# Last-step ordering of the feed-forward add and final normalisation across the vector, GpSimd and tensor queues, plus the start-up order of the weight loads on the scalar queue

A Trainium2 kernel in raw Bass, reviewed for correctness before it was run.

## The reference

~~~python
import numpy as np
import jax
import jax.numpy as jnp
def _softmax(x, axis=-1):
    return jax.nn.softmax(x, axis=axis)
def _gelu(x):
    return jax.nn.gelu(x, approximate=True)
def _silu(x):
    return jax.nn.silu(x)
def _sigmoid(x):
    return jax.nn.sigmoid(x)
def _layernorm(x, axis=-1, eps=1e-05):
    m = jnp.mean(x, axis=axis, keepdims=True)
    v = jnp.var(x, axis=axis, keepdims=True)
    return (x - m) / jnp.sqrt(v + eps)
def _scatter_add(tgt, idx, src, axis=0):
    return tgt.at[idx].add(src)
def _segment_sum(src, seg, n):
    return jax.ops.segment_sum(src, seg, n)
kernel_name = 'mk_decoder_postln_d1_seqx_r8_bf8306'
def setup_inputs(seed: int=0):
    np.random.seed(seed)
    _w = jnp.asarray
    def _rec_inputs():
        import jax
        import jax.numpy as jnp
        _rk = jax.random.key(seed)
        x = -0.000125 + 0.9999 * jax.random.normal(jax.random.fold_in(_rk, 1), (16, 128, 256), jnp.float32)
        _lenS = 128 - jax.random.randint(jax.random.fold_in(_rk, 7), (16,), 0, max(1, 128 // 4) + 1, jnp.int32)
        _lenS2 = 128 - jax.random.randint(jax.random.fold_in(_rk, 8), (16,), 0, max(1, 128 // 4) + 1, jnp.int32)
        _ctx_2048P = jax.random.normal(jax.random.fold_in(_rk, 11), (16, 16, 256), jnp.float32)
        _ctx_2048c = jax.random.dirichlet(jax.random.fold_in(_rk, 511), 0.3 * jnp.ones((16,), jnp.float32), (16, 128))
        _ctx_2048t = jnp.einsum('bsk,bkd->bsd', _ctx_2048c, _ctx_2048P)
        _ctx_2048t = _ctx_2048t * jax.lax.rsqrt(jnp.mean(jnp.square(_ctx_2048t)) + 1e-12) * 0.953939
        ctx_2048 = -0.000514642 + 1.00011 * (_ctx_2048t + 0.3 * jax.random.normal(jax.random.fold_in(_rk, 611), (16, 128, 256), jnp.float32))
        _validS = jnp.arange(128)[None, :] < _lenS[:, None]
        _validS2 = jnp.arange(128)[None, :] < _lenS2[:, None]
        _causal = jnp.tril(jnp.ones((128, 128), dtype=bool))
        mask_BxS2_bk0 = jnp.logical_not(jnp.broadcast_to(_validS2[:, :], (16, 128)))
        return (x, ctx_2048, mask_BxS2_bk0)
    x, ctx_2048, mask_BxS2_bk0 = _rec_inputs()
    def _L0_attn_setup():
        import jax, jax.numpy as jnp
        import numpy as np
        D_MODEL = 256
        N_HEADS = 16
        D_HEAD = D_MODEL // N_HEADS
        B, S = (2, 256)
        EPS = 1e-05
        def _mhsa(X, ln_g, ln_b, Wq, bq, Wk, bk, Wv, bv, Wo, bo):
            n_ctx = X.shape[-2]
            mu = jnp.mean(X, axis=-1, keepdims=True)
            var = jnp.mean(jnp.square(X - mu), axis=-1, keepdims=True)
            Xn = (X - mu) * jax.lax.rsqrt(var + EPS) * ln_g + ln_b
            def split_heads(t):
                return t.reshape(t.shape[:-1] + (N_HEADS, D_HEAD)).swapaxes(-2, -3)
            Q = split_heads(Xn @ Wq + bq)
            K = split_heads(Xn @ Wk + bk)
            V = split_heads(Xn @ Wv + bv)
            scores = jnp.einsum('bhqd,bhkd->bhqk', Q, K) / jnp.sqrt(jnp.float32(D_HEAD))
            causal = jnp.tril(jnp.ones((n_ctx, n_ctx), dtype=bool))
            scores = jnp.where(causal, scores, jnp.float32(-jnp.inf))
            A = jax.nn.softmax(scores, axis=-1)
            AV = jnp.einsum('bhqk,bhkd->bhqd', A, V)
            AV = AV.swapaxes(-2, -3).reshape(X.shape[:-1] + (D_MODEL,))
            return AV @ Wo + bo
        key = jax.random.key(seed)
        ks = jax.random.split(key, 10)
        sd = 1.0 / np.sqrt(D_MODEL)
        inp = {'X': jax.random.normal(ks[0], (B, S, D_MODEL), dtype=jnp.float32), 'ln_g': jnp.ones((D_MODEL,), jnp.float32), 'ln_b': jnp.zeros((D_MODEL,), jnp.float32), 'Wq': jax.random.uniform(ks[1], (D_MODEL, D_MODEL), jnp.float32, -sd, sd), 'bq': jax.random.uniform(ks[2], (D_MODEL,), jnp.float32, -sd, sd), 'Wk': jax.random.uniform(ks[3], (D_MODEL, D_MODEL), jnp.float32, -sd, sd), 'bk': jax.random.uniform(ks[4], (D_MODEL,), jnp.float32, -sd, sd), 'Wv': jax.random.uniform(ks[5], (D_MODEL, D_MODEL), jnp.float32, -sd, sd), 'bv': jax.random.uniform(ks[6], (D_MODEL,), jnp.float32, -sd, sd), 'Wo': jax.random.uniform(ks[7], (D_MODEL, D_MODEL), jnp.float32, -sd, sd), 'bo': jax.random.uniform(ks[8], (D_MODEL,), jnp.float32, -sd, sd)}
        return inp
    _L0_attn_all = _L0_attn_setup()
    _L0_attn_in = {k: v for k, v in _L0_attn_all.items() if k in ('ln_g', 'ln_b', 'Wq', 'bq', 'Wk', 'bk', 'Wv', 'bv', 'Wo', 'bo')}
    del _L0_attn_all
    def _L0_xattn_setup():
        import jax, jax.numpy as jnp
        import numpy as np
        H = 256
        NH = 16
        HD = H // NH
        EPS = 1e-06
        def rmsnorm(x, w, eps=EPS):
            var = jnp.mean(x * x, axis=-1, keepdims=True)
            return x * jax.lax.rsqrt(var + eps) * w
        key = jax.random.key(seed)
        ks = jax.random.split(key, 9)
        B, L, M = (4, 512, 32)
        s = 1.0 / np.sqrt(H)
        return {'hidden_states': jax.random.normal(ks[0], (B, L, H), dtype=jnp.float32), 'memory_tokens': jax.random.normal(ks[1], (B, M, H), dtype=jnp.float32), 'memory_mask': jax.random.randint(ks[2], (B, M), 0, 2).astype(bool), 'norm_w': jnp.ones((H,), dtype=jnp.float32), 'wq': jax.random.normal(ks[3], (H, H), dtype=jnp.float32) * s, 'wk': jax.random.normal(ks[4], (H, H), dtype=jnp.float32) * s, 'wv': jax.random.normal(ks[5], (H, H), dtype=jnp.float32) * s, 'wo': jax.random.normal(ks[6], (H, H), dtype=jnp.float32) * s, 'wg': jax.random.normal(ks[7], (H, H), dtype=jnp.float32) * s}
    _L0_xattn_all = _L0_xattn_setup()
    _L0_xattn_in = {k: v for k, v in _L0_xattn_all.items() if k in ('norm_w', 'wq', 'wk', 'wv', 'wo', 'wg')}
    del _L0_xattn_all
    def _L0_ffn_setup():
        import jax, jax.numpy as jnp
        import numpy as np
        NUM_EXPERTS = 8
        TOP_K = 2
        IN_DIM = 256
        BOT_DIM = 64
        BATCH, SEQ = (4, 256)
        def _gelu(x):
            return jax.nn.gelu(x, approximate=False)
        key = jax.random.key(seed)
        ks = jax.random.split(key, 8)
        scale_d = 1.0 / np.sqrt(IN_DIM)
        scale_b = 1.0 / np.sqrt(BOT_DIM)
        return {'hidden_states': jax.random.normal(ks[0], (BATCH, SEQ, IN_DIM), jnp.float32), 'gate_w': jax.random.normal(ks[1], (NUM_EXPERTS, IN_DIM), jnp.float32) * scale_d, 'wd': jax.random.normal(ks[2], (NUM_EXPERTS, BOT_DIM, IN_DIM), jnp.float32) * scale_d, 'bd': jnp.zeros((NUM_EXPERTS, BOT_DIM), jnp.float32), 'wu': jax.random.normal(ks[3], (NUM_EXPERTS, IN_DIM, BOT_DIM), jnp.float32) * scale_b * 0.02, 'bu': jnp.zeros((NUM_EXPERTS, IN_DIM), jnp.float32), 'ws_d': jax.random.normal(ks[4], (BOT_DIM, IN_DIM), jnp.float32) * scale_d, 'bs_d': jnp.zeros((BOT_DIM,), jnp.float32), 'ws_u': jax.random.normal(ks[5], (IN_DIM, BOT_DIM), jnp.float32) * scale_b * 0.02, 'bs_u': jnp.zeros((IN_DIM,), jnp.float32)}
    _L0_ffn_all = _L0_ffn_setup()
    _L0_ffn_in = {k: v for k, v in _L0_ffn_all.items() if k in ('gate_w', 'wd', 'bd', 'wu', 'bu', 'ws_d', 'bs_d', 'ws_u', 'bs_u')}
    del _L0_ffn_all
    return {'x': x, 'ctx_2048': ctx_2048, 'mask_BxS2_bk0': mask_BxS2_bk0, 'L0_attn_ln_g': _L0_attn_in['ln_g'], 'L0_attn_ln_b': _L0_attn_in['ln_b'], 'L0_attn_Wq': _L0_attn_in['Wq'], 'L0_attn_bq': _L0_attn_in['bq'], 'L0_attn_Wk': _L0_attn_in['Wk'], 'L0_attn_bk': _L0_attn_in['bk'], 'L0_attn_Wv': _L0_attn_in['Wv'], 'L0_attn_bv': _L0_attn_in['bv'], 'L0_attn_Wo': _L0_attn_in['Wo'], 'L0_attn_bo': _L0_attn_in['bo'], 'L0_xattn_norm_w': _L0_xattn_in['norm_w'], 'L0_xattn_wq': _L0_xattn_in['wq'], 'L0_xattn_wk': _L0_xattn_in['wk'], 'L0_xattn_wv': _L0_xattn_in['wv'], 'L0_xattn_wo': _L0_xattn_in['wo'], 'L0_xattn_wg': _L0_xattn_in['wg'], 'L0_ffn_gate_w': _L0_ffn_in['gate_w'], 'L0_ffn_wd': _L0_ffn_in['wd'], 'L0_ffn_bd': _L0_ffn_in['bd'], 'L0_ffn_wu': _L0_ffn_in['wu'], 'L0_ffn_bu': _L0_ffn_in['bu'], 'L0_ffn_ws_d': _L0_ffn_in['ws_d'], 'L0_ffn_bs_d': _L0_ffn_in['bs_d'], 'L0_ffn_ws_u': _L0_ffn_in['ws_u'], 'L0_ffn_bs_u': _L0_ffn_in['bs_u']}
def reference(x, ctx_2048, mask_BxS2_bk0, L0_attn_ln_g, L0_attn_ln_b, L0_attn_Wq, L0_attn_bq, L0_attn_Wk, L0_attn_bk, L0_attn_Wv, L0_attn_bv, L0_attn_Wo, L0_attn_bo, L0_xattn_norm_w, L0_xattn_wq, L0_xattn_wk, L0_xattn_wv, L0_xattn_wo, L0_xattn_wg, L0_ffn_gate_w, L0_ffn_wd, L0_ffn_bd, L0_ffn_wu, L0_ffn_bu, L0_ffn_ws_d, L0_ffn_bs_d, L0_ffn_ws_u, L0_ffn_bs_u):
    import jax
    import jax.numpy as jnp
    def _L0_attn_ref(X, ln_g, ln_b, Wq, bq, Wk, bk, Wv, bv, Wo, bo):
        import jax, jax.numpy as jnp
        import numpy as np
        D_MODEL = 256
        N_HEADS = 16
        D_HEAD = D_MODEL // N_HEADS
        B, S = (2, 256)
        EPS = 1e-05
        def _mhsa(X, ln_g, ln_b, Wq, bq, Wk, bk, Wv, bv, Wo, bo):
            n_ctx = X.shape[-2]
            mu = jnp.mean(X, axis=-1, keepdims=True)
            var = jnp.mean(jnp.square(X - mu), axis=-1, keepdims=True)
            Xn = (X - mu) * jax.lax.rsqrt(var + EPS) * ln_g + ln_b
            def split_heads(t):
                return t.reshape(t.shape[:-1] + (N_HEADS, D_HEAD)).swapaxes(-2, -3)
            Q = split_heads(Xn @ Wq + bq)
            K = split_heads(Xn @ Wk + bk)
            V = split_heads(Xn @ Wv + bv)
            scores = jnp.einsum('bhqd,bhkd->bhqk', Q, K) / jnp.sqrt(jnp.float32(D_HEAD))
            causal = jnp.tril(jnp.ones((n_ctx, n_ctx), dtype=bool))
            scores = jnp.where(causal, scores, jnp.float32(-jnp.inf))
            A = jax.nn.softmax(scores, axis=-1)
            AV = jnp.einsum('bhqk,bhkd->bhqd', A, V)
            AV = AV.swapaxes(-2, -3).reshape(X.shape[:-1] + (D_MODEL,))
            return AV @ Wo + bo
        return _mhsa(X, ln_g, ln_b, Wq, bq, Wk, bk, Wv, bv, Wo, bo)
    def _L0_xattn_ref(hidden_states, memory_tokens, memory_mask, norm_w, wq, wk, wv, wo, wg):
        import jax, jax.numpy as jnp
        import numpy as np
        H = 256
        NH = 16
        HD = H // NH
        EPS = 1e-06
        def rmsnorm(x, w, eps=EPS):
            var = jnp.mean(x * x, axis=-1, keepdims=True)
            return x * jax.lax.rsqrt(var + eps) * w
        B, L, C = hidden_states.shape
        M = memory_tokens.shape[1]
        scale = HD ** (-0.5)
        x = rmsnorm(hidden_states, norm_w)
        q = (x @ wq.T).reshape(B, L, NH, HD)
        k = (memory_tokens @ wk.T).reshape(B, M, NH, HD)
        v = (memory_tokens @ wv.T).reshape(B, M, NH, HD)
        attn = jnp.einsum('blhd,bmhd->bhlm', q, k) * scale
        attn = jnp.where(memory_mask[:, None, None, :], attn, -jnp.inf)
        attn = jax.nn.softmax(attn, axis=-1)
        attn = jnp.nan_to_num(attn, nan=0.0)
        out = jnp.einsum('bhlm,bmhd->blhd', attn, v).reshape(B, L, C)
        out = out @ wo.T
        gate = jax.nn.sigmoid(x @ wg.T)
        return gate * out
    def _L0_ffn_ref(hidden_states, gate_w, wd, bd, wu, bu, ws_d, bs_d, ws_u, bs_u):
        import jax, jax.numpy as jnp
        import numpy as np
        NUM_EXPERTS = 8
        TOP_K = 2
        IN_DIM = 256
        BOT_DIM = 64
        BATCH, SEQ = (4, 256)
        def _gelu(x):
            return jax.nn.gelu(x, approximate=False)
        B, S, D = hidden_states.shape
        x = hidden_states.reshape(-1, D)
        T = x.shape[0]
        logits = x @ gate_w.T
        probs = jax.nn.softmax(logits.astype(jnp.float32), axis=-1)
        rw, sel = jax.lax.top_k(probs, TOP_K)
        rw = rw / rw.sum(axis=-1, keepdims=True)
        rw = rw.astype(x.dtype)
        combine = jnp.zeros((T, NUM_EXPERTS), x.dtype).at[jnp.arange(T)[:, None], sel].add(rw)
        down = jnp.einsum('td,ebd->teb', x, wd) + bd[None]
        h = _gelu(down) * combine[:, :, None]
        expert_out = jnp.einsum('teb,edb->td', h, wu) + combine @ bu
        shared = _gelu(x @ ws_d.T + bs_d) @ ws_u.T + bs_u
        out = (expert_out + shared).reshape(B, S, D)
        return out
    x = _layernorm(x + _L0_attn_ref(x, L0_attn_ln_g, L0_attn_ln_b, L0_attn_Wq, L0_attn_bq, L0_attn_Wk, L0_attn_bk, L0_attn_Wv, L0_attn_bv, L0_attn_Wo, L0_attn_bo), axis=-1)
    x = _layernorm(x + _L0_xattn_ref(x, ctx_2048, mask_BxS2_bk0, L0_xattn_norm_w, L0_xattn_wq, L0_xattn_wk, L0_xattn_wv, L0_xattn_wo, L0_xattn_wg), axis=-1)
    x = _layernorm(x + _L0_ffn_ref(x, L0_ffn_gate_w, L0_ffn_wd, L0_ffn_bd, L0_ffn_wu, L0_ffn_bu, L0_ffn_ws_d, L0_ffn_bs_d, L0_ffn_ws_u, L0_ffn_bs_u), axis=-1)
    return x
_drawn_inputs = setup_inputs
def setup_inputs(seed=0):
    import zlib
    import numpy as np
    out = dict(_drawn_inputs(seed))
    spreads = {'L0_attn_ln_g': (1.0, 0.6),
     'L0_attn_ln_b': (0.0, 0.1),
     'L0_xattn_norm_w': (1.0, 0.2),
     'L0_ffn_bd': (0.0, 0.8),
     'L0_ffn_bu': (0.0, 0.1),
     'L0_ffn_bs_d': (0.0, 0.8),
     'L0_ffn_bs_u': (0.0, 0.1)}
    factors = {'L0_attn_bq': 8.0,
     'L0_attn_bk': 8.0,
     'L0_ffn_wd': 6.542,
     'L0_ffn_wu': 5.862,
     'L0_ffn_ws_d': 4.81,
     'L0_ffn_ws_u': 4.34}
    for name, (base, spread) in spreads.items():
        noise = np.random.default_rng([zlib.crc32(name.encode()), seed]).standard_normal(out[name].shape)
        drawn = base * np.exp(spread * noise) if base else spread * noise
        out[name] = jnp.asarray(drawn.astype(out[name].dtype))
    for name, factor in factors.items():
        out[name] = (out[name] * factor).astype(out[name].dtype)
    return out
~~~

## The kernel before

This version passed the check below.

Parts that the change does not touch are left out, as marked.

~~~python
import concourse.bass as bass
from concourse import mybir
from contextlib import ExitStack
F32 = mybir.dt.float32
BF16 = mybir.dt.bfloat16
U8 = mybir.dt.uint8
ALU = mybir.AluOpType
ACT = mybir.ActivationFunctionType
AX = mybir.AxisListType
NB = 16
P = 128
D = 256
KC = D // P
NH = 16
DH = D // NH
NR = 4
NE = 8
BD = 64
EC = NE * BD // P
SCALE = DH ** -0.5
BIG = -1.0e30
EPS_LN = 1e-5
EPS_RMS = 1e-6
def decoder_layer(nc, x, ctx_in, mask, cols_in, rows_in, wa_in, wo_a_in, wb_in, wdn_in, wup_in, wsu_in,
                  bsd_in, out):
    es = ExitStack()
    with es:
        def sb(name, shape, dt=F32):
            return es.enter_context(nc.sbuf_tensor(name, shape, dt))
        def sem(name):
            return es.enter_context(nc.semaphore(name))
        identf = sb("identf", [P, P])
        identb = sb("identb", [P, P], BF16)
        ones = sb("ones", [P, P])
        neg_half = sb("neg_half", [P, 2])
        causal = sb("causal", [P, P], BF16)
        head_row = sb("head_row", [P, NH, P], BF16)
# ... lines 38 to 50 left out
        bq_par = sb("bq_par", [P, KC, 2])
        bsd_col = sb("bsd_col", [BD, 1])
        rows = sb("rows", [1, 2, D])
        bvb = sb("bvb", [P, KC, P])
# ... lines 55 to 93 left out
        mv_x, mv_a, mv_b, mv_c = (sb(n, [P, 2]) for n in ("mv_x", "mv_a", "mv_b", "mv_c"))
        ve_x, ve_b, ve_c = (sb(n, [P, 1]) for n in ("ve_x", "ve_b", "ve_c"))
        ve_a, rs_a = (sb(n, [P, 2]) for n in ("ve_a", "rs_a"))
        rs_x, rs_b, rs_c = (sb(n, [P, 1]) for n in ("rs_x", "rs_b", "rs_c"))
        warm = sb("warm", [P, 1])
        lg_t = sb("lg_t", [P, P])
        lg, top8, is_largest, is_second, count, taken, chosen, side = (
# ... lines 101 to 109 left out
        S = es.enter_context(nc.psum_tensor("S", [P, NR, 2, 2, P], F32))
        G = [es.enter_context(nc.psum_tensor(f"G{i}", [P, 512], F32)) for i in range(4)]
        m_in, vec_in, wq_ld, wk_ld, wv_ld, wo_ld, wb_ld, wc_ld = (
            sem(n) for n in "m_in vec_in wq_ld wk_ld wv_ld wo_ld wb_ld wc_ld".split())
        x_ld = [sem(f"x_ld{i}") for i in range(2)]
        c_ld = [sem(f"c_ld{i}") for i in range(2)]
        out_st = [sem(f"out_st{i}") for i in range(2)]
        k_pool, k_fill, k_dve, k_mask, k_pe, k_ready = (sem(n) for n in "k_pool k_fill k_dve k_mask k_pe k_ready".split())
        (xn_ve, xn_rs, xn_ok, xbo_ok, t1_mm, t1_sb, qa_mm, ka_mm, qa_sb, ka_sb, v_mm, v_sb, sma_mm, nma_ok,
         mta_mm, mta_sb, sta_mm, ea_ok, em_ok, sa_mm, oa_mm, oa_sb, woa_mm, ya_ok, vea_ok, rsa_ok,
# ... lines 120 to 128 left out
        (ty_mm, ty_sb, dn2_mm, lgt_sb, dn1_mm, lt_mm, lg_ok, gap_ok, rth_ok, comb_ok, ct_mm, ct_sb,
         h_ok, ce_mm, hc_ok, up_mm, yc_ok, vec_ok, rsc_ok, out_ok) = (sem(n) for n in (
             "ty_mm ty_sb dn2_mm lgt_sb dn1_mm lt_mm lg_ok gap_ok rth_ok comb_ok ct_mm ct_sb "
             "h_ok ce_mm hc_ok up_mm yc_ok vec_ok rsc_ok out_ok").split())
        def wait(eng, signal, n):
            if isinstance(n, int):
# ... lines 135 to 138 left out
        def schedule(eng, step):
# ... lines 140 to 144 left out
            for s in range(NB - 2, NB + 2):
                step(s, s % 2)
        def live(s, lag):
            return not isinstance(s, int) or 0 <= s - lag < NB
        block = es.enter_context(nc.Block())
        @block.sync
        def _(sp):
# ... lines 152 to 156 left out
            sp.dma_start(vecs[:, :], cols_in).then_inc(vec_in, 16)
            for i, loaded in enumerate((wq_ld, wk_ld, wv_ld)):
                sp.dma_start(wa[:, :, i, :], wa_in[:, :, i, :]).then_inc(loaded, 16)
            load_c(0, 0)
            load_x(1, 1)
            sp.dma_start(wb[:, :, :, :], wb_in).then_inc(wb_ld, 16)
            def step(s, p):
                if not isinstance(s, int) or s + 2 < NB:
                    wait(sp, xn_ok, s + 1)
                    wait(sp, xbo_ok, s + 1)
                    load_x(s + 2, p)
                if not isinstance(s, int) or s + 1 < NB:
                    wait(sp, kb_mm, s)
                    load_c(s + 1, 1 - p)
                if live(s, 2):
                    wait(sp, out_ok, s - 1)
                    sp.dma_start(out[bass.ds(s - 2, 1), :, :].rearrange("a t d -> (a t) d"),
# ... lines 174 to 178 left out
        def _(pool):
            gp = nc.gpsimd
            gp.memset(identf[:, :], 0.0)
            gp.memset(identb[:, :], 0.0).then_inc(k_pool, 1)
            pool.wait_ge(k_pool, 1)
            gp.affine_select(out=identf[:, :], in_=identf[:, :], compare_op=ALU.not_equal, fill=1.0,
                             base=0, pattern=[[-1, P]], channel_multiplier=1)
            gp.affine_select(out=identb[:, :], in_=identb[:, :], compare_op=ALU.not_equal, fill=1.0,
                             base=0, pattern=[[-1, P]], channel_multiplier=1).then_inc(k_pool, 1)
            def patterns():
                gp.memset(causal[:, :], 0.0)
                gp.memset(head_row[:, :, :], 1.0)
                gp.memset(expert_row[:, :, :], 0.0).then_inc(k_pool, 1)
                pool.wait_ge(k_pool, 3)
                gp.affine_select(out=causal[:, :], in_=causal[:, :], compare_op=ALU.is_ge, fill=BIG,
                                 base=0, pattern=[[-1, P]], channel_multiplier=1)
                gp.affine_select(out=head_row[:, :, :], in_=head_row[:, :, :], compare_op=ALU.is_equal, fill=0.0,
                                 base=0, pattern=[[1, NH], [0, P]], channel_multiplier=-1)
                for part in range(3):
                    if part:
                        pool.wait_ge(k_pool, 3 + part)
                    last = gp.affine_select(out=expert_row[:, :, :].rearrange("e j (a b) -> e j a b", a=2),
                                            in_=expert_row[:, :, :].rearrange("e j (a b) -> e j a b", a=2),
                                            compare_op=ALU.not_equal, fill=0.5, base=NE * part,
                                            pattern=[[2, EC], [1, 2], [0, BD]], channel_multiplier=-1)
                    last.then_inc(k_pool, 1)
            def rstd(ve, rs, ve_ok, rs_ok, n):
                wait(pool, ve_ok, n)
                gp.tensor_tensor(rs[:, :], ve[:, :], neg_half[:, 0:rs.shape[1]], ALU.pow).then_inc(rs_ok, 1)
            def residual(n, p):
                wait(pool, ya_ok, n - 2)
                gp.tensor_tensor(x_bo[p][:, :], x_in[p][:, :], row_bc[:, 0, :], ALU.add).then_inc(xbo_ok, 1)
            def queries_b(n):
                wait(pool, qb_sb, n)
                for a in range(2):
                    last = gp.tensor_tensor(q_m[:, a, :, :], q_b[:, :, a, :],
                                            other[:, a:a + 1].unsqueeze(1).to_broadcast([P, KC, P]), ALU.add)
                last.then_inc(qm_ok, 1)
            pool.wait_ge(k_fill, 1)
            rstd(ve_x, rs_x, xn_ve, xn_rs, 1)
            patterns()
            def step(s, p):
                if live(s + 1, 0):
                    rstd(ve_x, rs_x, xn_ve, xn_rs, s + 2)
                if isinstance(s, int) and s == 0:
                    pool.wait_ge(k_ready, 1)
                    residual(1, 0)
                if live(s + 1, 0):
                    residual(s + 2, 1 - p)
                if live(s, 0):
                    wait(pool, ob_mm, s - 1)
                    gp.tensor_copy(cols[p][:, :], key_cols[:, bass.ds(s, 1), :].rearrange("p a c -> p (a c)")).then_inc(col_ok, 1)
                if live(s, 1) and not live(s, 0):
                    queries_b(s)
                if live(s, 2):
                    rstd(ve_b, rs_b, veb_ok, rsb_ok, s - 1)
                if live(s, 1) and live(s, 0):
                    queries_b(s)
                if live(s, 2):
                    wait(pool, x2_ok, s - 1)
                    wait(pool, yc_ok, s - 2)
                    gp.tensor_tensor(x2_b[:, :], x2[:, :], row_bc[:, 1, :], ALU.add).then_inc(x2b_ok, 1)
                if live(s, 0):
                    wait(pool, col_ok, s + 1)
                    wait(pool, ea_ok, s + 1)
                    gp.tensor_tensor(den_b[p][:, 0::2, :], den_a[:, 0::2, :],
                                     cols[p][:, 1:2].unsqueeze(1).to_broadcast([P, 2, DH]), ALU.mult).then_inc(bm_ok, 1)
                    gp.affine_select(out=e_a[:, :, :, :, :].rearrange("p r c a q -> p (r c a) q"),
                                     in_=e_a[:, :, :, :, :].rearrange("p r c a q -> p (r c a) q"),
                                     compare_op=ALU.is_ge, fill=0.0, base=0, pattern=[[0, NH], [1, P]],
                                     channel_multiplier=-1).then_inc(em_ok, 1)
                if live(s, 2):
                    rstd(ve_c, rs_c, vec_ok, rsc_ok, s - 1)
                if live(s, 0):
                    rstd(ve_a, rs_a, vea_ok, rsa_ok, s + 1)
            schedule(pool, step)
        @block.scalar
        def _(act):
            ac = nc.scalar
            act.dma_start(mask_u8[:, :], mask).then_inc(m_in, 16)
            act.dma_start(rows[:, :, :], rows_in).then_inc(wo_ld, 16)
            act.dma_start(wo_a[:, :, :], wo_a_in).then_inc(wo_ld, 16)
            act.dma_start(bsd_col[:, :], bsd_in).then_inc(wc_ld, 16)
            act.dma_start(wdn[:, :, :], wdn_in).then_inc(wc_ld, 16)
            act.dma_start(wsu[:, :], wsu_in).then_inc(wc_ld, 16)
            act.dma_start(wup[:, :, :], wup_in).then_inc(wc_ld, 16)
            act.wait_ge(k_fill, 1)
            ac.activation(warm[:, :], neg_half[:, 0:1], ACT.Exp)
            act.wait_ge(vec_in, 16)
            def first_t(s):
                wait(act, t1_mm, s + 1)
                for k in range(KC):
                    last = ac.activation(t1[:, k, :], G[2][:, k * P:(k + 1) * P], ACT.Identity,
                                         scale=g_col[:, k:k + 1], bias=b_col[:, k:k + 1])
                last.then_inc(t1_sb, 1)
            def keys_a(n):
                wait(act, ka_mm, n)
                for c in range(KC):
                    last = ac.activation(k_a[:, c, :], G[1][:, c * P:(c + 1) * P], ACT.Identity,
                                         bias=bk_col[:, c:c + 1])
                last.then_inc(ka_sb, 1)
            first_t(0)
            keys_a(1)
            def step(s, p):
                A, B, B2 = live(s, 0), live(s, 1), live(s, 2)
                def turned_maxima_b():
                    wait(act, mtb_mm, s)
                    ac.activation(nmt_b[0:NH, :], S[0:NH, 0, 0, 0, 0:64].bitcast(BF16), ACT.Copy).then_inc(mtb_sb, 1)
                if isinstance(s, int) and s == 1:
                    act.wait_ge(wc_ld, 64)
                if A or B:
                    act.wait_ge(v_mm, s + 1)
                if A:
                    wait(act, oa_mm, s)
                    last = ac.activation(v_a[:, :, 0::2, :], G[0][:, 0:256].rearrange("p (a b d) -> p a b d", b=2, d=DH), ACT.Copy)
                if B:
                    wait(act, bm_ok, s)
                    wait(act, ob_mm, s - 2)
                    last = ac.activation(v_b[1 - p][:, :, 0::2, :], G[0][:, 256:512].rearrange("p (a b d) -> p a b d", b=2, d=DH),
                                         ACT.Copy, scale=cols[1 - p][:, 0:1])
                if A or B:
                    last.then_inc(v_sb, 1)
                if B:
                    wait(act, tx_mm, s)
                    wait(act, gb_mm, s - 1)
                    for k in range(KC):
                        last = ac.activation(t2[:, 0, k, :], G[2][:, k * P:(k + 1) * P], ACT.Copy,
                                             scale=nw_col[:, k:k + 1])
                    last.then_inc(tx_sb, 1)
                    wait(act, kb_mm, s)
                    ac.activation(k_b[:, :, :].rearrange("p c t -> p (c t)"), G[0][:, 0:256], ACT.Copy).then_inc(kb_sb, 1)
                if A:
                    wait(act, mta_mm, s + 1)
                    ac.activation(nmt_a[0:NH, :], S[0:NH, 0, 0, 0, 0:64].bitcast(BF16), ACT.Copy).then_inc(mta_sb, 1)
                if live(s + 1, 0):
                    first_t(s + 1)
                if A:
                    wait(act, mk_mm, s + 1)
                    wait(act, km_ok, s - 1)
                    for a in range(2):
                        last = ac.activation(mask_t[p][:, a, :], G[2][:, 256:256 + P], ACT.Copy, scale=other[:, a:a + 1])
                    last.then_inc(mk_sb, 1)
                if B2:
                    wait(act, ty_mm, s - 1)
                    ac.activation(t2[:, 1, :, :].rearrange("p k t -> p (k t)"), G[1][:, 0:256], ACT.Copy).then_inc(ty_sb, 1)
                if B:
                    wait(act, gb_mm, s)
                    wait(act, zb_ok, s - 1)
                    ac.activation(gate[:, :], G[3][:, 0:256], ACT.Tanh, scale=0.5).then_inc(gate_ok, 1)
                if B2:
                    wait(act, dn2_mm, s - 1)
                    ac.activation(lg_t[BD:BD + NE, :], G[1][BD:BD + NE, 0:P], ACT.Copy).then_inc(lgt_sb, 1)
                    ac.activation(hs[0:BD, :], G[1][0:BD, 0:P], ACT.Gelu, bias=bsd_col[:, :])
                    wait(act, gap_ok, s - 1)
                    ac.activation(rth[:, :], gap[:, :], ACT.Tanh, scale=0.5).then_inc(rth_ok, 1)
                    if B and not A:
                        turned_maxima_b()
                    wait(act, dn1_mm, s - 1)
                    for j in range(EC):
                        last = ac.activation(h[:, j, :], G[0][:, j * P:(j + 1) * P], ACT.Gelu, bias=bd_col[:, j:j + 1])
                    last.then_inc(h_ok, 1)
                    ac.activation(warm[:, :], neg_half[:, 0:1], ACT.Exp)
                if A:
                    wait(act, sta_mm, s + 1)
                    ac.activation(e_a[:, :, :, :, :].rearrange("p r c a q -> p (r c a q)"),
                                  S[:, :, :, :, :].rearrange("p r c a q -> p (r c a q)"), ACT.Exp,
                                  scale=SCALE).then_inc(ea_ok, 1)
                if live(s + 1, 0):
                    keys_a(s + 2)
                if B and A:
                    turned_maxima_b()
                if B:
                    wait(act, stb_mm, s)
                    ac.activation(e_b[:, :, :, :, :].rearrange("p r c a q -> p (r c a q)"),
                                  S[:, :, :, :, :].rearrange("p r c a q -> p (r c a q)"), ACT.Exp,
                                  scale=SCALE, bias=cols[1 - p][:, 2:3]).then_inc(eb_ok, 1)
            schedule(act, step)
        @block.vector
        def _(dve):
# ... lines 358 to 394 left out
            def first_norm(n, p, loaded):
                dve.wait_ge(x_ld[p], loaded)
                stats(x_in[p][:, :], st_x, mv_x, ve_x, xn_ve)
                wait(dve, xn_rs, n)
                if not isinstance(n, int) or n > 1:
                    dve.wait_ge(t1_mm, n - 1)
                v.tensor_scalar(xn[:, :], x_in[p][:, :], mv_x[:, 0:1], rs_x[:, :], ALU.subtract, ALU.mult).then_inc(xn_ok, 1)
            def queries_a(n):
# ... lines 403 to 408 left out
                last.then_inc(qa_sb, 1)
            for tile, value in ((neg_half, -0.5), (ones, 1.0), (mask_add, 0.0),
                                (comb3_t, 0.0), (hs, 0.0), (nmt_a, 0.0), (nmt_b, 0.0)):
                v.memset(tile[:, :], value)
# ... lines 413 to 416 left out
            dve.drain()
            v.memset(den_a[:, 1:2, :], 0.0).then_inc(k_fill, 1)
            dve.wait_ge(k_pool, 2)
            v.reduce_sum(parity[:, :], identf[:, :].rearrange("p (r a d) -> p a r d", a=2, d=DH), axis=AX.XY)
# ... lines 421 to 446 left out
                dve.drain()
                wait(dve, rth_ok, n)
                for dst in (comb[:, :], comb3[:, 0, :]):
                    v.scalar_tensor_tensor(out=dst, in0=side[:, :], scalar=rth[:, :], in1=chosen[:, :],
                                           op0=ALU.mult, op1=ALU.add)
                dve.drain()
                v.tensor_tensor(crest[:, :], comb[:, :], comb3[:, 0, :], ALU.subtract)
                dve.drain()
                v.tensor_copy(comb3[:, 1, :], crest[:, :])
                dve.drain()
                v.tensor_tensor(comb3[:, 2, :], crest[:, :], comb3[:, 1, :], ALU.subtract).then_inc(comb_ok, 1)
            def step(s, p):
                A, B, B2 = live(s, 0), live(s, 1), live(s, 2)
                def add_c(n):
                    wait(dve, up_mm, n)
                    wait(dve, x2b_ok, n)
                    v.tensor_tensor(y_c[:, :], G[2][:, 0:256], x2_b[:, :], ALU.add).then_inc(yc_ok, 1)
                    dve.drain()
                    stats(y_c[:, :], st_c, mv_c, ve_c, vec_ok)
                def norm_c(n, p):
                    wait(dve, rsc_ok, n)
                    if not isinstance(n, int) or n >= 3:
                        dve.wait_ge(out_st[p], 8 * n - 8 - 8 * p)
                    v.tensor_scalar(o_out[p][:, :], y_c[:, :], mv_c[:, 0:1], rs_c[:, :], ALU.subtract, ALU.mult).then_inc(out_ok, 1)
                def queries_b():
                    wait(dve, qb_mm, s)
                    for a in range(2):
                        last = v.tensor_scalar(q_b[:, :, a, :], G[3][:, 0:256].rearrange("p (c t) -> p c t", c=KC),
                                               parity[:, a:a + 1], None, ALU.mult)
                    last.then_inc(qb_sb, 1)
                def keys_b():
                    wait(dve, kb_sb, s)
                    wait(dve, mk_sb, s)
                    for a in range(2):
                        last = v.scalar_tensor_tensor(out=k_m[:, a, :, :], in0=k_b[:, :, :], scalar=parity[:, a:a + 1],
                                                      in1=mask_t[1 - p][:, a, :].unsqueeze(1).to_broadcast([P, KC, P]),
                                                      op0=ALU.mult, op1=ALU.add)
                    last.then_inc(km_ok, 1)
                def maxima_b():
                    wait(dve, smb_mm, s)
                    v.tensor_reduce(nm_b[:, :], S[:, :, :, :, :].rearrange("p r c a k -> p (r c a) k"),
                                    op=ALU.max, axis=AX.X, negate=True).then_inc(nmb_ok, 1)
                if live(s + 1, 0):
                    first_norm(s + 2, 1 - p, 8 * (s + 1) + 16 - 8 * (1 - p))
                if B2:
                    wait(dve, sb_mm, s - 1)
                    v.reciprocal(rec_b[:, :], G[1][:, 0:256])
                    dve.drain()
                    wait(dve, ob_mm, s - 1)
                    v.tensor_tensor(o_b[:, :, :].rearrange("p c t -> p (c t)"), G[3][:, 0:256], rec_b[:, :], ALU.mult).then_inc(ob_sb, 1)
                if A:
                    wait(dve, sma_mm, s + 1)
                    v.tensor_reduce(nm_a[:, :], S[:, :, :, :, :].rearrange("p r c a k -> p (r c a) k"),
                                    op=ALU.max, axis=AX.X, negate=True).then_inc(nma_ok, 1)
                if isinstance(s, int) and s == 0:
                    set_up_rows()
                if B2 and not B:
                    add_c(s - 2)
                if B2:
                    wait(dve, wob_mm, s - 1)
                    v.scalar_tensor_tensor(out=z_b[:, :], in0=gate[:, :], scalar=1.0, in1=G[1][:, 0:256],
                                           op0=ALU.add, op1=ALU.mult).then_inc(zb_ok, 1)
                    if B and not A:
                        queries_b()
                        keys_b()
                    dve.drain()
                    v.scalar_tensor_tensor(out=y_b[:, :], in0=z_b[:, :], scalar=0.5, in1=x1[p][:, :],
                                           op0=ALU.mult, op1=ALU.add)
                    dve.drain()
                    stats(y_b[:, :], st_b, mv_b, ve_b, veb_ok)
                if B and A:
                    queries_b()
                if B2 and not B:
                    norm_c(s - 2, 1 - p)
                if B2:
                    wait(dve, rsb_ok, s - 1)
                    wait(dve, x2b_ok, s - 2)
                    v.tensor_scalar(x2[:, :], y_b[:, :], mv_b[:, 0:1], rs_b[:, :], ALU.subtract, ALU.mult).then_inc(x2_ok, 1)
                if B and A:
                    keys_b()
                if B and not A:
                    maxima_b()
                if B2:
                    router(s - 1)
                    wait(dve, ct_mm, s - 1)
                    v.tensor_copy(comb3_t[0:3 * NE, :], G[2][0:3 * NE, 0:64].bitcast(BF16))
                    v.tensor_scalar(hs[BD:BD + NE, :], G[2][0:NE, 64:192], 0.5, None, ALU.mult).then_inc(ct_sb, 1)
                if B2:
                    wait(dve, ce_mm, s - 1)
                    wait(dve, h_ok, s - 1)
                    v.tensor_tensor(hc[:, :, :].rearrange("p j t -> p (j t)"), h[:, :, :].rearrange("p j t -> p (j t)"),
                                    G[0][:, :], ALU.mult).then_inc(hc_ok, 1)
                if live(s + 1, 0):
                    queries_a(s + 2)
                if A and B:
                    maxima_b()
                if A:
                    wait(dve, sa_mm, s + 1)
                    v.reciprocal(rec_a[:, :], G[0][:, 0:256])
                    dve.drain()
                    wait(dve, oa_mm, s + 1)
                    v.tensor_tensor(o_a[:, :, :].rearrange("p c t -> p (c t)"), G[3][:, 0:256], rec_a[:, :], ALU.mult).then_inc(oa_sb, 1)
                if B2 and (A or not B):
                    add_c(s - 1)
                    norm_c(s - 1, p)
                if A:
                    wait(dve, woa_mm, s + 1)
                    wait(dve, xbo_ok, s + 1)
                    v.tensor_tensor(y_a[:, :], G[1][:, 0:256], x_bo[p][:, :], ALU.add).then_inc(ya_ok, 1)
                    dve.drain()
                    stats(y_a[:, :], st_a, mv_a, ve_a, vea_ok, rms=True)
                    wait(dve, rsa_ok, s + 1)
                    v.tensor_scalar(xr[:, :], y_a[:, :], mv_a[:, 0:1], rs_a[:, 1:2], ALU.subtract, ALU.mult).then_inc(xr_ok, 1)
                    v.tensor_scalar(x1[p][:, :], y_a[:, :], mv_a[:, 0:1], rs_a[:, 0:1], ALU.subtract, ALU.mult)
            schedule(dve, step)
        @block.tensor
        def _(pe):
            mm = nc.tensor.matmul
            def project_t(dst, w, i, src):
                for m in range(KC):
                    for k in range(KC):
                        last = mm(dst[:, m * P:(m + 1) * P], w[:, k, i, m * P:(m + 1) * P], src[:, k, :],
                                  start=(k == 0), stop=(k == KC - 1))
                return last
            def project(dst, src, w, i):
                for k in range(KC):
                    last = mm(dst, src[:, k, :], w[:, k, i, :], start=(k == 0), stop=(k == KC - 1))
                return last
            def high(t):
                return t.bitcast(BF16)
            def products(pairs, start):
                for c, a, q, k in pairs:
                    for r in range(NR):
                        g = slice(32 * r, 32 * r + 32)
                        last = mm(S[:, r, c, a, :], q[g, :], k[g, :], start=(start and c == 0 and a == 0),
# ... lines 582 to 629 left out
            nc.tensor.transpose(G[0][:, 0:NB], mask_f[:, :], identf[0:NB, 0:NB]).then_inc(k_pe, 1)
            pe.wait_ge(wq_ld, 16)
            query_a(0)
            pe.wait_ge(wk_ld, 16)
# ... lines 634 to 642 left out
                mm(G[3][:, D:2 * D], ones[0:1, :], rows[:, 1, :], start=True, stop=True).then_inc(k_pe, 1)
            def step(s, p):
                A, B, B2 = live(s, 0), live(s, 1), live(s, 2)
                if isinstance(s, int) and s == 0:
                    pe.wait_ge(wv_ld, 16)
                    pe.wait_ge(k_dve, 2)
                    pe.wait_ge(k_pool, 6)
                if isinstance(s, int) and s == 1:
                    pe.wait_ge(wb_ld, 16)
                    pe.wait_ge(wc_ld, 64)
                def maxima_b():
                    wait(pe, qm_ok, s)
                    wait(pe, km_ok, s)
                    wait(pe, ea_ok, s + 1)
                    products([(c, a, q_m[:, a, c, :], k_m[:, a, c, :]) for c in range(KC) for a in range(2)],
                             True).then_inc(smb_mm, 1)
                def up(n, part):
                    if part == 0:
                        wait(pe, ct_sb, n)
                        mm(G[2][:, 0:256], hs[:, :], wsu[:, :], start=True, stop=False)
                        return
                    wait(pe, hc_ok, n)
                    for j in range(EC):
                        last = mm(G[2][:, 0:256], hc[:, j, :], wup[:, j, :], start=False, stop=(j == EC - 1))
                    last.then_inc(up_mm, 1)
                def turn_maxima_b():
                    wait(pe, nmb_ok, s)
                    nc.tensor.transpose(S[0:NH, 0, 0, 0, 0:64].bitcast(BF16), nm_b[:, :], identb[:, :]).then_inc(mtb_mm, 1)
                if A:
                    wait(pe, t1_sb, s + 1)
                if A or B:
                    wait(pe, oa_sb, s)
                if A:
                    last = project(G[0][:, 0:256], t1, wa, 2)
                if B:
                    pe.wait_ge(c_ld[1 - p], 8 * (s - 1) + 16 - 8 * (1 - p))
                    last = project(G[0][:, 256:512], c_t[1 - p], wb, 3)
                if A or B:
                    last.then_inc(v_mm, 1)
                if A and not B2:
                    wait(pe, qa_sb, s + 1)
                    wait(pe, ka_sb, s + 1)
                    wait(pe, ea_ok, s)
                    scores_for_max_a().then_inc(sma_mm, 1)
                if isinstance(s, int) and s == 0:
                    set_up_rows()
                if B:
                    wait(pe, yc_ok, s - 2)
                    wait(pe, xr_ok, s)
                    turn(G[2][:, 0:256], xr).then_inc(tx_mm, 1)
                if B2:
                    wait(pe, eb_ok, s - 1)
                    wait(pe, ya_ok, s)
                    sums(G[1], e_b, den_b[p]).then_inc(sb_mm, 1)
                    wait(pe, oa_sb, s)
                    values(G[3], v_b[p], e_b).then_inc(ob_mm, 1)
                if B2 and not B:
                    up(s - 2, 0)
                    up(s - 2, 1)
                if A and B2:
                    wait(pe, qa_sb, s + 1)
                    wait(pe, ka_sb, s + 1)
                    wait(pe, eb_ok, s - 1)
                    scores_for_max_a().then_inc(sma_mm, 1)
                if B:
                    pe.wait_ge(v_sb, s + 1)
                    project_t(G[0][:, 0:256], wb, 2, c_t[1 - p]).then_inc(kb_mm, 1)
                if B2:
                    wait(pe, ob_sb, s - 1)
                    project(G[1][:, 0:256], o_b, wb, 4).then_inc(wob_mm, 1)
                if B:
                    wait(pe, tx_sb, s)
                    wait(pe, ob_sb, s - 1)
                    wait(pe, oa_sb, s)
                    project_t(G[3][:, 0:256], wb, 0, t2[:, 0, :, :]).then_inc(qb_mm, 1)
                if A:
                    wait(pe, nma_ok, s + 1)
                    nc.tensor.transpose(S[0:NH, 0, 0, 0, 0:64].bitcast(BF16), nm_a[:, :], identb[:, :]).then_inc(mta_mm, 1)
                wait(pe, tx_sb, s)
                if A:
                    if isinstance(s, int) and s == 0:
                        pe.wait_ge(k_mask, 1)
                    mm(G[2][:, 256:256 + P], head_row[:, bass.ds(s, 1), :].rearrange("p a t -> p (a t)"), mask_add[:, :],
                       start=True, stop=True).then_inc(mk_mm, 1)
                if live(s + 1, 0):
                    first_t(s + 1)
                if A:
                    wait(pe, mta_sb, s + 1)
                    scores_t(q_a, k_a, nmt_a, 0)
                if B and not A:
                    maxima_b()
                if B2:
                    wait(pe, x2_ok, s - 1)
                    wait(pe, zb_ok, s - 1)
                    turn(G[1][:, 0:256], x2).then_inc(ty_mm, 1)
                if B:
                    wait(pe, qb_sb, s)
                    project(G[3][:, 0:256], t2[:, 0, :, :], wb, 1).then_inc(gb_mm, 1)
                if B2:
                    wait(pe, ty_sb, s - 1)
                    for k in range(KC):
                        last = mm(G[1][0:BD + NE, 0:P], wdn[:, k, NE * BD:], t2[:, 1, k, :], start=(k == 0), stop=(k == KC - 1))
                    last.then_inc(dn2_mm, 1)
                    wait(pe, kb_sb, s)
                    for j in range(EC):
                        if j == (2 if A else 1):
                            wait(pe, lgt_sb, s - 1)
                            wait(pe, t1_sb, s + 2)
                            wait(pe, mk_sb, s + 1)
                            wait(pe, tx_sb, s)
                            mm(G[2][:, 0:NE], lg_t[BD:BD + NE, :], identf[BD:BD + NE, BD:BD + NE],
                               start=True, stop=True).then_inc(lt_mm, 1)
                        for k in range(KC):
                            last = mm(G[0][:, j * P:(j + 1) * P], wdn[:, k, j * P:(j + 1) * P], t2[:, 1, k, :],
                                      start=(k == 0), stop=(k == KC - 1))
                    last.then_inc(dn1_mm, 1)
                if A:
                    scores_t(q_a, k_a, nmt_a, 1).then_inc(sta_mm, 1)
                if live(s + 1, 0):
                    wait(pe, gate_ok, s)
                    if isinstance(s, int) and s == 0:
                        pe.wait_ge(k_ready, 1)
                    query_a(s + 1)
                if B and not A:
                    turn_maxima_b()
                    wait(pe, mtb_sb, s)
                    scores_t(q_b, k_b, nmt_b, 0)
                if B2:
                    wait(pe, comb_ok, s - 1)
                    nc.tensor.transpose(G[2][0:NE, 64:192], comb[:, :], identf[:, :])
                    nc.tensor.transpose(G[2][0:3 * NE, 0:64].bitcast(BF16), comb3[:, :, :].rearrange("p a e -> p (a e)"),
                                        identb[:, :]).then_inc(ct_mm, 1)
                if B and not A:
                    scores_t(q_b, k_b, nmt_b, 1).then_inc(stb_mm, 1)
                if live(s + 1, 0):
                    wait(pe, h_ok, s - 1)
                    key_a(s + 1)
                if B2:
                    wait(pe, ct_sb, s - 1)
                    wait(pe, h_ok, s - 1)
                    for j in range(EC):
                        last = mm(G[0][:, j * P:(j + 1) * P], expert_row[:, j, :], comb3_t[:, :], start=True, stop=True)
                    last.then_inc(ce_mm, 1)
                if B2 and (A or not B):
                    up(s - 1, 0)
                if A and B:
                    maxima_b()
                if B2 and (A or not B):
                    up(s - 1, 1)
                if A:
                    wait(pe, em_ok, s + 1)
# ... lines 794 to 815 left out
_OUT = ((NB, P, D), "float32")
def kernel(x, ctx_2048, mask_BxS2_bk0, L0_attn_ln_g, L0_attn_ln_b, L0_attn_Wq, L0_attn_bq, L0_attn_Wk,
# ... lines 818 to 823 left out
    A = np.asarray
# ... lines 825 to 846 left out
    for name, a in laid_out:
        a = np.ascontiguousarray(a)
        arrays[f"in_{name}"] = a
        args.append(nc.dram_tensor(f"in_{name}", a.shape, mybir.dt.from_np(a.dtype), kind="ExternalInput").ap())
    out = nc.dram_tensor("out", _OUT[0], mybir.dt.from_np(np.dtype(_OUT[1])), kind="ExternalOutput").ap()
# ... lines 852 to 855 left out
~~~

## The change

The last step (s = 17) carries the leftover up-projection, residual add and normalisation of batch element 15, beside the whole tail of element 16. The change moves that leftover work behind the critical chain of element 16: the tensor engine issues `up(s - 2, ...)` after the `wob_mm` projection, and the vector engine runs `add_c(s - 2)` and `norm_c(s - 2, 1 - p)` after producing `x2`. GpSimd moves the matching `rstd(ve_c, ...)` of element 15 from step 16 to step 17, behind the `rstd(ve_b, ...)` of element 16. At start-up the scalar queue holds its large weight loads until `wq_ld` has arrived, so that the first query weights load sooner.

~~~diff
--- before.py
+++ after.py
@@ -231,8 +231,10 @@
                 if live(s, 1) and not live(s, 0):
                     queries_b(s)
                 if live(s, 2):
                     rstd(ve_b, rs_b, veb_ok, rsb_ok, s - 1)
+                if live(s, 2) and not live(s, 1):
+                    rstd(ve_c, rs_c, vec_ok, rsc_ok, s - 2)
                 if live(s, 1) and live(s, 0):
                     queries_b(s)
                 if live(s, 2):
                     wait(pool, x2_ok, s - 1)
@@ -246,9 +248,9 @@
                     gp.affine_select(out=e_a[:, :, :, :, :].rearrange("p r c a q -> p (r c a) q"),
                                      in_=e_a[:, :, :, :, :].rearrange("p r c a q -> p (r c a) q"),
                                      compare_op=ALU.is_ge, fill=0.0, base=0, pattern=[[0, NH], [1, P]],
                                      channel_multiplier=-1).then_inc(em_ok, 1)
-                if live(s, 2):
+                if live(s, 2) and (live(s, 0) or not live(s, 1)):
                     rstd(ve_c, rs_c, vec_ok, rsc_ok, s - 1)
                 if live(s, 0):
                     rstd(ve_a, rs_a, vea_ok, rsa_ok, s + 1)
             schedule(pool, step)
@@ -256,15 +258,16 @@
         def _(act):
             ac = nc.scalar
             act.dma_start(mask_u8[:, :], mask).then_inc(m_in, 16)
             act.dma_start(rows[:, :, :], rows_in).then_inc(wo_ld, 16)
+            act.dma_start(bsd_col[:, :], bsd_in).then_inc(wc_ld, 16)
+            act.wait_ge(k_fill, 1)
+            ac.activation(warm[:, :], neg_half[:, 0:1], ACT.Exp)
+            act.wait_ge(wq_ld, 16)
             act.dma_start(wo_a[:, :, :], wo_a_in).then_inc(wo_ld, 16)
-            act.dma_start(bsd_col[:, :], bsd_in).then_inc(wc_ld, 16)
             act.dma_start(wdn[:, :, :], wdn_in).then_inc(wc_ld, 16)
             act.dma_start(wsu[:, :], wsu_in).then_inc(wc_ld, 16)
             act.dma_start(wup[:, :, :], wup_in).then_inc(wc_ld, 16)
-            act.wait_ge(k_fill, 1)
-            ac.activation(warm[:, :], neg_half[:, 0:1], ACT.Exp)
             act.wait_ge(vec_in, 16)
             def first_t(s):
                 wait(act, t1_mm, s + 1)
                 for k in range(KC):
@@ -499,10 +502,8 @@
                     v.tensor_reduce(nm_a[:, :], S[:, :, :, :, :].rearrange("p r c a k -> p (r c a) k"),
                                     op=ALU.max, axis=AX.X, negate=True).then_inc(nma_ok, 1)
                 if isinstance(s, int) and s == 0:
                     set_up_rows()
-                if B2 and not B:
-                    add_c(s - 2)
                 if B2:
                     wait(dve, wob_mm, s - 1)
                     v.scalar_tensor_tensor(out=z_b[:, :], in0=gate[:, :], scalar=1.0, in1=G[1][:, 0:256],
                                            op0=ALU.add, op1=ALU.mult).then_inc(zb_ok, 1)
@@ -515,14 +516,15 @@
                     dve.drain()
                     stats(y_b[:, :], st_b, mv_b, ve_b, veb_ok)
                 if B and A:
                     queries_b()
-                if B2 and not B:
-                    norm_c(s - 2, 1 - p)
                 if B2:
                     wait(dve, rsb_ok, s - 1)
                     wait(dve, x2b_ok, s - 2)
                     v.tensor_scalar(x2[:, :], y_b[:, :], mv_b[:, 0:1], rs_b[:, :], ALU.subtract, ALU.mult).then_inc(x2_ok, 1)
+                if B2 and not B:
+                    add_c(s - 2)
+                    norm_c(s - 2, 1 - p)
                 if B and A:
                     keys_b()
                 if B and not A:
                     maxima_b()
@@ -695,11 +697,8 @@
                     wait(pe, ya_ok, s)
                     sums(G[1], e_b, den_b[p]).then_inc(sb_mm, 1)
                     wait(pe, oa_sb, s)
                     values(G[3], v_b[p], e_b).then_inc(ob_mm, 1)
-                if B2 and not B:
-                    up(s - 2, 0)
-                    up(s - 2, 1)
                 if A and B2:
                     wait(pe, qa_sb, s + 1)
                     wait(pe, ka_sb, s + 1)
                     wait(pe, eb_ok, s - 1)
@@ -709,8 +708,11 @@
                     project_t(G[0][:, 0:256], wb, 2, c_t[1 - p]).then_inc(kb_mm, 1)
                 if B2:
                     wait(pe, ob_sb, s - 1)
                     project(G[1][:, 0:256], o_b, wb, 4).then_inc(wob_mm, 1)
+                if B2 and not B:
+                    up(s - 2, 0)
+                    up(s - 2, 1)
                 if B:
                     wait(pe, tx_sb, s)
                     wait(pe, ob_sb, s - 1)
                     wait(pe, oa_sb, s)
~~~

## The check

The check is the build for the chip, then a run in the instruction-level simulator with its race detector on. The run must end, and the outputs must be finite and agree with the reference within bounds. The ways it can end:

A. it passes
B. a data race: two accesses to the same memory (SBUF, PSUM or DRAM) that nothing orders, a PSUM bank conflict among them
C. a semaphore race: a wait that different increments can meet, or an increment or clear that is not ordered with a wait and can change what the wait sees
D. deadlock or hang: instructions wait on each other for ever, whether the build finds the cycle, the simulator stops, or the run times out
E. NaN or inf turns up in an output or on the way
F. wrong values: finite, but they differ from the reference by more than the check allows
G. a read of memory that was never written or still holds another tile's data, or an access out of bounds
H. the build refuses the kernel: no space, an operand or instruction that the hardware rules do not allow, or a check of the builder such as low-precision accumulation
I. the chip stops the program with an error

## The review, before the run

With NB = 16, A holds for s = 0..15, B for 1..16 and B2 for 2..17. `B2 and not B` is therefore s = 17 only, where s - 2 = 15 and s - 1 = 16. The other guards leave steps 0 to 15 unchanged.

**PSUM bank G[2] at s = 17 (least trusted).**
- PE writes `G[2][:, 0:256]` in `up(15, 0)` and `up(15, 1)`. DVE reads it in `add_c(15)` after `up_mm` 15, so that direction is ordered.
- The next writer of the same bytes is PE's router transpose, `mm(G[2][:, 0:NE], lg_t[...], ...)`, on columns 0..7 and all partitions. It must come after DVE's read.
- In ordinary steps the order comes from `wait(pe, yc_ok, s - 2)` before `turn(G[2][:, 0:256], xr)`. That line sits under `if B:` and does not run at s = 17.
- Before the change, DVE ran `add_c(15)` ahead of `z_b` and `x2`. PE's `wait(pe, x2_ok, s - 1)` and `wait(pe, zb_ok, s - 1)` therefore covered the read.
- Now `add_c(15)` comes after the instruction that increments `x2_ok`, so neither wait covers it.

PE's remaining route to the write is `x2_ok` 16, `turn(G[1])`, `ty_mm`, ACT's copy, `ty_sb`, `dn2_mm`, ACT's `lg_t` copy, `lgt_sb` 16, then the matmul at j == 1. The other waits there are `kb_sb`, `t1_sb`, `mk_sb` and `tx_sb`. They concern work of earlier steps, and DVE signals none of them. ACT waits on nothing that DVE does after `x2` before it raises `lgt_sb`; its `gap_ok` wait comes later.

So nothing orders DVE's read of `G[2][:, 0:256]` before PE's write of `G[2][:, 0:NE]`. Simulated timing probably runs the add first, because PE's route crosses ACT twice, so the values may be right. A detector that follows semaphores still sees an unordered read and write. The Trainium skill's PSUM page says the chip does not arbitrate between two engines on one bank and quadrant, so a semaphore is required.

**rstd counts.** Pool skips `ve_c` at s = 16. At s = 17 it runs it for 15 and then for 16, so `rsc_ok` still totals 16. `ve_c` 16 is written after DVE waited for `rsc_ok` 15, and `rs_c` 16 after `norm_c(15)`. Safe.

**Deadlock at s = 17.** Pool does `rs_b` 16, waits `vec_ok` 15, then waits `x2_ok` 16 and `yc_ok` 15. DVE does `x2` (needing `rsb_ok` 16 and `x2b_ok` 15), `add_c(15)`, then waits `rsc_ok` 15. `x2b_ok` 15 comes from Pool's step 16, whose wait on `yc_ok` needs only 14. PE reaches `up(15)` after `ob_sb` 16, which DVE gives earlier. There is no cycle.

**x2_b.** Pool overwrites it after `yc_ok` 15, and DVE reads it after `x2b_ok` 15. Safe.

**hs and hc.** `up(15)` precedes `dn2_mm` 16 and `ce_mm` 16 in PE order. The rewrites of `hs` by ACT and of `hc` by DVE wait on those, and DVE's part of `hs` waits on `ct_mm` 16. Safe.

**G[1].** `wob_mm` no longer waits behind `up(15)`. Its operand and the reciprocal's read are covered by `ob_sb` 16. Safe.

**Output buffer.** `norm_c(15, 0)` waits for `out_st[0]` at 8*15 - 8 = 112, which is seven stores and correct.

**Start-up loads.** `wo_ld` still totals 32 and `wc_ld` 64, and the consumers shown wait for 64. `wq_ld` comes from SP and `k_fill` from DVE's memsets; neither visibly depends on the delayed loads.

**Numerics and shapes.** No operand or formula changes.

Chances: A 0.10, B 0.82, C 0.02, D 0.03, E 0.005, F 0.015, G 0.005, H 0.003, I 0.002.

Forecast: B.

## The result

The version failed with a data race.

~~~text
PsumBankConflict: PSUM bank conflict (core 0): PE WRITE(G2) and the earlier DVE READ(G2) both use PSUM bank 6, partitions 0-31, and nothing orders them: the earlier instruction is DVE instruction #868 and engine PE is only synchronized with DVE instructions through #867. Two engines may not access one 2048-byte PSUM bank within the same 32-partition quadrant at the same time, reads included and whether or not their bytes overlap (here partitions 0-127 on DVE and 0-127 on PE): the bank is one single-ported RAM per partition and the hardware does not arbitrate. On trn2 the NEFF runs to completion and NRT reports TRAINIUM_NC_ERROR_TYPE_PSUM_COLLISION (NRT_EXEC_COMPLETED_WITH_ERR, code 1004), a colliding read can return corrupted data and a colliding Activation or DVE write is mostly dropped; measured for every pairing of a PE write, an Activation read or write and a DVE read or write in one block, clean across quadrants and across banks. Order the two with a semaphore wait, or put them on different banks. (neuron-cc's scheduler fences such pairs, in a pass concourse does not run; Tile serializes the accesses to each PSUM bank.)
Prior Instruction I-1287 : DVE TensorTensor wait:S[x2b_ok]>=15 out=[dt.float32@y_c_set:[[256, 128], [1, 256]]] in=[dt.float32@G2_set:[[512, 128], [1, 256]], dt.float32@x2_b_set:[[256, 128], [1, 256]]] op=AluOpType.add  update:S[yc_ok]++1
Current Instruction I-2801 :  PE Matmult wait:S[tx_sb]>=16 out=[dt.float32@G2_set:[[512, 128], [1, 8]]] in=[dt.float32@identf_set+8256:[[128, 8], [1, 8]], dt.float32@lg_t_set+8192:[[128, 8], [1, 128]]] start_tensor_calc=True stop_tensor_calc=True tile_size=(32, 128) tile_position=(64, 0)  update:S[lt_mm]++1
~~~

## The repair

A later version passed the same check. Against the failing version:

~~~diff
--- before.py
+++ after.py
@@ -745,18 +745,19 @@
                     for k in range(KC):
                         last = mm(G[1][0:BD + NE, 0:P], wdn[:, k, NE * BD:], t2[:, 1, k, :], start=(k == 0), stop=(k == KC - 1))
                     last.then_inc(dn2_mm, 1)
                     wait(pe, kb_sb, s)
                     for j in range(EC):
                         if j == (2 if A else 1):
                             wait(pe, lgt_sb, s - 1)
                             wait(pe, t1_sb, s + 2)
                             wait(pe, mk_sb, s + 1)
+                            wait(pe, yc_ok, s - 2)
                             wait(pe, tx_sb, s)
                             mm(G[2][:, 0:NE], lg_t[BD:BD + NE, :], identf[BD:BD + NE, BD:BD + NE],
                                start=True, stop=True).then_inc(lt_mm, 1)
                         for k in range(KC):
                             last = mm(G[0][:, j * P:(j + 1) * P], wdn[:, k, j * P:(j + 1) * P], t2[:, 1, k, :],
                                       start=(k == 0), stop=(k == KC - 1))
                     last.then_inc(dn1_mm, 1)
                 if A:
                     scores_t(q_a, k_a, nmt_a, 1).then_inc(sta_mm, 1)
~~~

## Why

**The lines.** The fault is on the vector queue, in the block that now follows the `x2` instruction:

`if B2 and not B:` / `add_c(s - 2)` / `norm_c(s - 2, 1 - p)`

With NB = 16 the guard holds only at s = 17. So `add_c` runs there with n = 15, which matches the reported wait `x2b_ok>=15` and the update of `yc_ok`. Its add reads `G[2][:, 0:256]`.

The other party is the router matmul on the tensor queue, `mm(G[2][:, 0:NE], lg_t[BD:BD + NE, :], ...)`, which updates `lt_mm`. It must be the one of step 17. The matmul of step 16 stands on PE before `up(15, 1)`, and the add waits for `up_mm` 15, so that matmul could not follow the read. The reported `tx_sb>=16` at s = 17 suggests that the `wait` helper caps its target at 16, but its body is left out.

**The bank.** `S` holds 4 * 2 * 2 * 128 = 2048 fp32 per partition, or 8192 bytes, which fills four banks. If tensors are placed in order of allocation, `G[2]` is bank 6, as the message says.

**How the order was lost.** Before the change, `add_c(15)` stood ahead of the `z_b` instruction on DVE. PE waits for `zb_ok` and `x2_ok` before `turn(G[1][:, 0:256], x2)`, and that turn precedes the router matmul. Either wait therefore also covered the read of `G[2]`.

After the change, the last DVE instruction that PE knows to be done is the one that raises `x2_ok`. Apart from its waits, the add is the next DVE instruction. This fits "only synchronized with DVE instructions through #867" against #868.

The remaining waits before the matmul do not help. `ty_sb` and `lgt_sb` come from ACT, and ACT's work up to `lgt_sb` needs nothing that DVE does after `x2`. `kb_sb`, `t1_sb`, `mk_sb` and `tx_sb` belong to earlier work. The usual guard, `wait(pe, yc_ok, s - 2)` before `turn(G[2][:, 0:256], xr)`, is under `if B:` and is skipped at s = 17.

The read did come first in the simulated run. The checker objects because only timing put it first.

**The repair.** It adds one line, `wait(pe, yc_ok, s - 2)`, before the router matmul and outside any `if B:`. At s = 17 it asks for 15. The increment is attached to the add that reads the bank, so reaching 15 means the read has completed.

This is a cure and does not merely silence the checker. The two instructions share columns 0 to 7, so the wait restores a needed write-after-read order. For s from 2 to 16 the line repeats the wait already made under `if B:`.

It adds no cycle. `yc_ok` 15 needs `up_mm` 15, which stands earlier on PE, and `x2b_ok` 15 from GpSimd's step 16. The repaired version passed.

**Lines with no part in it.** The repair keeps the GpSimd edits to `rstd(ve_c, ...)`, the later place of `up(s - 2, ...)` on PE and the reordered weight loads on ACT. With all of these in place the check passes.

**Not settled.** The output shows this one conflict and no comparison with the reference, so whether the failing version's outputs were right is not known. How much time separates the add from the matmul is not shown.

## On a chip

It could do harm on a chip, because nothing but timing separates the two accesses. The Trainium skill's PSUM page says that a TensorE write beside a VectorE read of one bank and quadrant raises the collision error and can corrupt the read; and by the code, a matmul that came earlier would replace columns 0 to 7 of batch element 15's up-projection before the add. In the simulated order the read came first, and whether a chip would ever overlap or reverse the two was not run.

## The review in hindsight

The review named the right pair, the right trip and the right class. The deciding step was to ask, for the moved read of `G[2]`, which wait of the next PE writer stood behind it: "Now `add_c(15)` comes after the instruction that increments `x2_ok`, so neither wait covers it."

It then found that the ordinary guard, `wait(pe, yc_ok, s - 2)`, sits under `if B:` and is skipped at s = 17. It followed the remaining route through ACT up to `lgt_sb` and noted that the `gap_ok` wait comes later, which closed the last possible indirect order.

Its guess that the add would still run first in simulation agrees with the message, which calls the DVE read the earlier access. The message's #867 and #868 match its account of the last covered instruction and the first uncovered one. The places it marked safe are consistent with the repair, which leaves them as they were and passes.

## What to carry to other kernels

When an instruction moves later on its engine's queue, list every semaphore increment it moved past. Any engine that relied on one of those increments to know the moved access was done has lost that order, unless another wait covers the access. Check the first and last trips of a software pipeline separately, because a guard that covers ordinary trips may sit under a condition that is false there. For PSUM, find the next access, read or write, to the same bank and quadrant by another engine and name the wait that puts it after the moved access.
